# A change to a kernel

A Trainium2 kernel in raw Bass. Each change is traced through the code before it is run; then its result is given, and at the end why.

## The inputs

The reference program's inputs, by name, type and shape:

~~~text
L0_attn_x: float32 [8, 1024, 256]
L0_attn_W_in: float32 [256, 512]
L0_attn_b_in: float32 [512]
L0_attn_conv_w: float32 [256, 1, 4]
L0_attn_conv_b: float32 [256]
L0_attn_W_bc: float32 [256, 32]
L0_attn_b_bc: float32 [32]
L0_attn_W_dt: float32 [256, 256]
L0_attn_b_dt: float32 [256]
L0_attn_A_log: float32 [256, 16]
L0_attn_D: float32 [256]
L0_attn_W_out: float32 [256, 256]
L0_attn_b_out: float32 [256]
L0_attn_ln_g: float32 [256]
L0_attn_ln_b: float32 [256]
L0_ffn_ln_g: float32 [256]
L0_ffn_ln_b: float32 [256]
L0_ffn_aw1: float32 [256, 1024]
L0_ffn_ab1: float32 [1024]
L0_ffn_aw2: float32 [1024, 256]
L0_ffn_ab2: float32 [256]
L0_ffn_gate_w: float32 [256, 6]
L0_ffn_gate_b: float32 [6]
L0_ffn_ew1: float32 [6, 256, 512]
L0_ffn_eb1: float32 [6, 512]
L0_ffn_ew2: float32 [6, 512, 256]
L0_ffn_eb2: float32 [6, 256]
L0_ffn_gens: float32 [4, 256, 256]
L0_ffn_gc_w: float32 [512, 1]
L0_ffn_gc_b: float32 [1]
L0_c: float32 [8, 256]
L0_wmod: float32 [256, 1536]
~~~

## The kernel

This version passes the check below. Parts that the changes do not touch are left out, as marked.

~~~python
import concourse.bass as bass
from concourse import mybir
from contextlib import ExitStack
from math import factorial
f32 = mybir.dt.float32
f16 = mybir.dt.float16
bf16 = mybir.dt.bfloat16
ALU = mybir.AluOpType
ACT = mybir.ActivationFunctionType
AX = mybir.AxisListType.X
def build_adaln_mamba_moe(nc, a, out):
    NB, T, D = a["L0_attn_x"].shape
    NS = a["L0_attn_A_log"].shape[1]
    NE, _, H = a["L0_ffn_ew1"].shape
    HA = a["L0_ffn_aw1"].shape[1]
    P = 128
    KD = D // P
    CH = 512
    NT = CH // P
    CPB = T // CH
    NC = NB * CPB
    TAPS = a["L0_attn_conv_w"].shape[2]
    MA = HA // P
    ME = H // P
    MT = MA + NE * ME
    NOUT = NT + NE * NT
    D1 = D + 1
    RING = 6
    WS = 64.0
    EPS = 1e-5
    SQUARINGS = 4
    TAYLOR = 12
    NROT = a["L0_ffn_gens"].shape[0]
    assert CPB == 2 and KD == 2 and NT == 4 and NS == 16 and ME == 4 and MA == 8
    ctx = ExitStack()
    with ctx:
        def sb(name, shape, dt=f32):
            return ctx.enter_context(nc.sbuf_tensor(name, shape, dt))
        def pb(name, shape=(P, 512), dt=f32):
            return ctx.enter_context(nc.psum_tensor(name, list(shape), dt))
        def sem(name):
            return ctx.enter_context(nc.semaphore(name))
# ... lines 43 to 46 left out
        w1h = sb("w1h", [P, KD, MT * P], f16)
        w1l = sb("w1l", [P, KD, MT * P], f16)
        w2 = sb("w2", [P, MT, D1])
        gate_w = sb("gate_w", [P, KD, NE])
        b1 = sb("b1", [P, MT])
        b_in = sb("b_in", [P, 4])
        b_gh = sb("b_gh", [P, KD])
# ... lines 54 to 56 left out
        b_bc = sb("b_bc", [P, 1])
# ... lines 58 to 64 left out
        ab2_bc = sb("ab2_bc", [P, D1])
        gate_b_bc = sb("gate_b_bc", [P, NE])
        gcb_half = sb("gcb_half", [P, 1])
        eb2r = sb("eb2r", [NE, D1])
        ident = sb("ident", [P, P])
        sel = sb("sel", [P, 2 * NS], bf16)
        before = sb("before", [P, NE, NE])
        after = sb("after", [P, NE, NE])
        neg_half = sb("neg_half", [P, NT])
        eps = sb("eps", [P, NT])
        spare = sb("spare", [P, 1])
        ring = sb("ring", [P, RING, KD, CH])
        u = sb("u", [P, KD, CH])
        xin = sb("xin", [P, NT, D])
        xr = sb("xr", [P, 2, NT, D])
        res = sb("res", [P, NT, D])
# ... lines 81 to 83 left out
        th = sb("th", [P, KD, CH])
        sg = sb("sg", [P, KD, CH])
        bcs = sb("bcs", [P, 2, CH], bf16)
        bcf = sb("bcf", [P, CH])
        dt = sb("dt", [P, KD, CH])
        dtx = sb("dtx", [P, 2, KD, CH])
        xnT = sb("xnT", [P, KD, CH])
        xnh = sb("xnh", [P, KD, CH], f16)
        xnl = sb("xnl", [P, KD, CH], f16)
        rows = sb("rows", [P, 5, D])
        gb_fin = sb("gb_fin", [P, D])
        hid = sb("hid", [P, 2, ME, CH])
        ab = sb("ab", [P, NT, D1])
        na = sb("na", [P, NT, D1])
        y = sb("y", [P, KD, CH])
        state = sb("state", [P, NS, KD])
        st_f = sb("st_f", [P, NT, 6]); mv_f = sb("mv_f", [P, NT, 2]); rs_f = sb("rs_f", [P, NT])
        st_b = sb("st_b", [P, NT, 6]); mv_b = sb("mv_b", [P, NT, 2]); rs_b = sb("rs_b", [P, NT])
        lg = sb("lg", [P, NT, NE]); lgm = sb("lgm", [P, NT, 1]); lgs = sb("lgs", [P, NT, 1])
        rk = sb("rk", [P, NT, NE, NE]); rk2 = sb("rk2", [P, NT, NE, NE]); rsum = sb("rsum", [P, NT, NE])
        wE = sb("wE", [P, NT, NE])
        wT = bcf[0:NE, :]
        zs = sb("zs", [P, NT, 1])
        gt = sb("gt", [P, NT, 1])
        bcp = [pb(f"bcp{i}") for i in range(3)]
        hp = [pb(f"hp{i}") for i in range(2)]
        ep = [pb(f"ep{i}") for i in range(2)]
        misc = pb("misc")
# ... lines 112 to 117 left out
        s_ex_pe = sem("s_ex_pe"); s_ex_v = sem("s_ex_v"); s_ex_a = sem("s_ex_a"); s_v0 = sem("s_v0"); s_ex_q = sem("s_ex_q")
        s_v_pe = sem("s_v_pe"); s_v_ev = sem("s_v_ev")
        s_rt_pe = sem("s_rt_pe"); s_rt_ev = sem("s_rt_ev"); s_r_pe = sem("s_r_pe"); s_r_ev = sem("s_r_ev")
        s_aw = sem("s_aw")
        s_x_in = sem("s_x_in"); s_xr_in = [sem(f"s_xr_in{q}") for q in range(2)]; s_rows_in = sem("s_rows_in"); s_gbf_in = sem("s_gbf_in")
        s_out = sem("s_out")
        s_f_stat = sem("s_f_stat"); s_f_rstd = sem("s_f_rstd"); s_f_hat = sem("s_f_hat"); s_f_t = sem("s_f_t")
# ... lines 125 to 129 left out
        s_hc = sem("s_hc"); s_y = sem("s_y"); s_yinit = sem("s_yinit"); s_y2 = sem("s_y2")
        s_o_pe = sem("s_o_pe"); s_res = sem("s_res"); s_b_stat = sem("s_b_stat"); s_b_rstd = sem("s_b_rstd")
        s_b_hat = sem("s_b_hat"); s_x1 = sem("s_x1"); s_h2 = sem("s_h2"); s_base = sem("s_base")
        s_x_t = sem("s_x_t"); s_xn = sem("s_xn"); s_xnl = sem("s_xnl")
        s_lg_pe = sem("s_lg_pe"); s_rt = sem("s_rt"); s_rexp = sem("s_rexp"); s_w = sem("s_w")
        s_wt_pe = sem("s_wt_pe"); s_wt = sem("s_wt"); s_n_pe = sem("s_n_pe"); s_na = sem("s_na")
        s_hid = sem("s_hid"); s_gelu = sem("s_gelu"); s_eo = sem("s_eo"); s_eo_ev = sem("s_eo_ev")
        s_zs = sem("s_zs"); s_gate = sem("s_gate"); s_wsum = sem("s_wsum"); s_gth4 = sem("s_gth4"); s_mix = sem("s_mix"); s_fin = sem("s_fin")
        rows_dram = nc.dram_tensor("mod_rows", (NB, 5 * D), f32, kind="Internal").ap()
        PLACE = [[n % RING for n in range(NS)], [4, 5, 0, 1, 2, 3, 4, 5, 0, 1, 4, 5, 2, 3, 4, 5]]
        def place_before(q, n):
            return next(m for m in range(n - 1, -NS - 1, -1) if PLACE[q if m >= 0 else 1 - q][m % NS] == PLACE[q][n])
        def on(c):
            return not isinstance(c, int) or 0 <= c < NC
        def wait(eng, s, value):
            if not isinstance(value, int) or value > 0:
                eng.wait_ge(s, value)
# ... lines 147 to 162 left out
        LOOP = True
        LOOP0, LOOP1 = 2, (NC - 2) // 2
        MISC = [("logits", -2, s_rt, 5, 1), ("o0", -1, s_res, 2, 1), ("o1", -1, s_res, 2, 2),
# ... lines 166 to 169 left out
        MISC_AT = {m[0]: i for i, m in enumerate(MISC)}
        def misc_free(eng, use, s):
            for back in range(1, 3 * len(MISC)):
                i = MISC_AT[use] - back
                steps_ago = -(i // len(MISC))
                _, delta, done, per, idx = MISC[i % len(MISC)]
                c = s - steps_ago + delta
                if on(c):
                    eng.wait_ge(done, per * c + idx)
                    return
# ... lines 180 to 182 left out
        def xm(i, slot):
            n = i * 6 + slot
            return (w1f + [hidf])[n // 8][:, n % 8, :].rearrange("p (k c) -> p k c", k=KD)
        eye = xnT[:, 0, :].rearrange("p (k c) -> p k c", k=KD)
        ex_bank = [hp[0], hp[1], ep[0], ep[1]]
        ROUNDS = [("T", 0, 0, 1), ("P", 1, 0, 2), ("P", 2, 1, 3), ("P", 1, 2, 4), ("P", 3, 4, 4), ("P", 3, 4, 4),
                  ("P", 3, 4, 4)]
        V_ROUNDS = (3, 4, 5, 6)
# ... lines 191 to 193 left out
        def round_taken(rd, i):
            by_v = rd in V_ROUNDS
            return (s_ex_v if by_v else s_ex_a), NROT * sum((q in V_ROUNDS) == by_v for q in range(rd)) + i + 1
        def setup_round(s, n):
            if s == -1 and n % 2 == 0:
                return n // 2
            if s == 0 and n % 2 == 0 and 8 + n // 2 < len(ROUNDS):
                return 8 + n // 2
            return None
        assert len(ROUNDS) == 16
        PAIRS = (MT - MA) // 2
# ... lines 205 to 213 left out
        prow2 = sg[0:NB, 0, 0:D]
        sign = sg[0:NB, 1, 0:2 * D].rearrange("p (r c) -> p r c", r=2)
        aw_tmp = res
        g1_bc = na[:, 2, 0:D]
        eb2T = na[:, 3, 0:KD * NE].rearrange("p (k e) -> p k e", k=KD)
        V = [ab[:, 0:KD, :], na[:, 0:KD, :]]
        rT = [hid[:, 1, i, :].rearrange("p (t k c) -> p t k c", t=2, k=KD) for i in range(2)]
        c_tay = [1.0 / factorial(j) for j in range(TAYLOR + 1)]
        SC = 2.0 ** -SQUARINGS
        W1_SLOT0 = 5
        def tok(c_half, b):
            return lambda t: t[b, c_half * CH:(c_half + 1) * CH, :].rearrange("(t p) d -> p t d", p=P)
        block = ctx.enter_context(nc.Block())
        @block.sync
        def _(sp):
            X = a["L0_attn_x"]
            n_mod = [0]
            def ld(s, dst, src):
                sp.dma_start(dst, src).then_inc(s, 16)
            colk = lambda v: v.rearrange("(k p) -> p k", p=P)
            with nc.allow_non_contiguous_dma(reason="small parameters, once"):
# ... lines 235 to 266 left out
                ld(s_ld_ffn, V[0][:, :, D:D1], a["L0_ffn_gc_w"][D:2 * D, :].rearrange("(k p) o -> p k o", p=P))
                for k in range(KD):
                    ld(s_ld_ffn, eb2T[:, k, :], a["L0_ffn_eb2"][:, k * P:(k + 1) * P].rearrange("e p -> p e"))
                ld(s_ld_ffn, w2[:, 0:MA, 0:D], a["L0_ffn_aw2"].rearrange("(m p) d -> p m d", p=P))
                for e in range(NE):
                    ld(s_ld_ffn, w2[:, MA + e * ME:MA + (e + 1) * ME, 0:D],
                       a["L0_ffn_ew2"][e].rearrange("(m p) d -> p m d", p=P))
# ... lines 274 to 280 left out
            def load_piece(j):
                src = a["L0_ffn_aw1"][:, j * H:(j + 1) * H] if j < 2 else a["L0_ffn_ew1"][j - 2]
                sp.dma_start(stage[j % 2], src.rearrange("(k p) n -> p k n", p=P)).then_inc(s_ld_stage[j % 2], 16)
            def step(it, r):
                s = 2 * it + r
                batch = lambda d: it + (r + d) // 2
                par = lambda d: (r + d) % 2
                if on(s - 1):
                    wait(sp, s_fin, 2 * (s - 2))
                    sp.dma_start(xr[:, par(-1), :, :], tok(par(-1), batch(-1))(X)).then_inc(s_xr_in[par(-1)], 16)
                if isinstance(s, int) and s == 1:
                    sp.wait_ge(s_v_ev, 2 * NROT)
                    load_piece(0)
                    load_piece(1)
                if on(s - 3) and r == 0 and on(s - 2):
                    wait(sp, s_fin, 2 * (s - 2))
                    sp.dma_start(gb_fin[:], rows_dram[batch(-2), 4 * D:5 * D].partition_broadcast(P))\
                        .then_inc(s_gbf_in, 16)
                if on(s + 2):
                    wait(sp, s_f_t, 2 * (s + 2))
                    sp.dma_start(xin[:], tok(par(2), batch(2))(X)).then_inc(s_x_in, 16)
                if isinstance(s, int) and s == 1:
                    for j in range(2, MT // ME):
                        sp.wait_ge(s_hi, j - 1)
                        sp.wait_ge(s_lo, j - 1)
                        load_piece(j)
                if r == 0 and on(s - 1) and on(s):
                    wait(sp, s_base, 2 * (s - 1) + 2)
                    sp.dma_start(rows[:], rows_dram[batch(0), :].partition_broadcast(P)
                                 .rearrange("p (r c) -> p r c", r=5)).then_inc(s_rows_in, 16)
            run_steps(sp, step)
        N_LD_MOD = 16 * (1 + KD + 2)
        N_LD_ATTN = 16 * (2 + 8 + 8)
        N_LD_FFN = 16 * (10 + KD + 1 + NE)
        @block.gpsimd
        def _(g):
            G = nc.gpsimd
# ... lines 318 to 335 left out
            def rstd(mv, rs, ready, value, done, per_c):
                g.wait_ge(ready, value)
                G.tensor_tensor(rs[:], mv[:, :, 1], eps[:], ALU.add).then_inc(done, 1)
                g.wait_ge(done, per_c + 1)
                G.tensor_tensor(rs[:], rs[:], neg_half[:], ALU.pow).then_inc(done, 1)
            tmp_rows = xnT[:, :, :].rearrange("p k c -> p (k c)").rearrange("p (t d) -> p t d", t=NT)
            def row(r):
                return rows[:, r:r + 1, :].to_broadcast([P, NT, D])
            g.wait_ge(s_ld_attn, N_LD_ATTN)
            g.wait_ge(s_rows_out, 32)
            def step(it, r):
                s = 2 * it + r
                par = lambda d: (r + d) % 2
                for n in range(NS):
# ... lines 350 to 366 left out
                        else:
                            g.wait_ge(s_y, i)
                        G.tensor_tensor(y[:], y[:], ring[:, PLACE[par(0)][n], :, :], ALU.add).then_inc(s_y, 1)
                    if n == 0 and on(s + 1):
                        rstd(mv_f, rs_f, s_f_stat, 8 * (s + 1) + 8, s_f_rstd, 2 * (s + 1))
                    if n == 2 and on(s - 3):
                        c = s - 3
# ... lines 374 to 380 left out
                    if on(s - 1):
                        c = s - 1
                        X = xr[:, par(-1), :, :]
# ... lines 384 to 421 left out
        def _(pe):
            M = nc.tensor.matmul
            TR = nc.tensor.transpose
# ... lines 425 to 467 left out
            R = V[NROT % 2]
            def fold_round(j):
# ... lines 470 to 473 left out
                    last.then_inc(s_r_pe, 1)
                if j < PAIRS:
                    if j == 1:
                        pe.wait_ge(s_r_ev, 1)
                    if j >= 2:
                        pe.wait_ge(s_rt_ev, j - 1)
                    for t in range(2):
# ... lines 481 to 484 left out
                if j >= 1:
                    jj = j - 1
                    pe.wait_ge(s_rt_ev, jj + 1)
                    for t in range(2):
                        if jj >= 1:
                            pe.wait_ge(s_r_ev, 2 * (jj - 1) + t + 2)
                        for k in range(KD):
                            last = M(ep[t][:, 0:D1], rT[jj % 2][:, t, k, :], R[:, k, :], start=(k == 0), stop=(k == KD - 1))
                        last.then_inc(s_r_pe, 1)
            def setup(s, n):
                rd = setup_round(s, n)
                if rd is not None:
                    exp_round(rd)
                if s == 1 and n < NROT:
                    chain_round(n)
                if s == 1 and n >= NROT - 1:
                    fold_round(n - NROT + 1)
# ... lines 502 to 504 left out
            def spread(c, n, j, q):
                i = 2 * n + j
                prev = i - 3 if i >= 3 else {0: 30, 1: 31, 2: 29}[i] - 2 * NS
                wait(pe, s_hc if prev % 2 else s_dbx, NS * c + prev // 2 + 1)
                M(bcp[i % 3][:], sel[:, j * NS + n:j * NS + n + 1].to_broadcast([P, P]), bcs[:, q, :],
                  start=True, stop=True).then_inc(s_bb, 1)
            def step(it, r):
# ... lines 512 to 589 left out
                def second(o):
                    j0, nk, t = (0, MA, o) if o < NT else (2 + (o - NT) // NT, ME, (o - NT) % NT)
                    wait(pe, s_eo_ev, NOUT * m + o - 1)
                    if o == 0 and isinstance(m, int) and m == 0:
                        pe.wait_ge(s_aw, 6)
                        pe.wait_ge(s_r_ev, MT - MA + 1)
                    pe.wait_ge(s_gelu, MT * m + ME * j0 + nk)
                    for kk in range(nk):
                        last = M(ep[o % 2][:, 0:D1], hid[:, (j0 + kk // ME) % 2, kk % ME, t * P:(t + 1) * P],
                                 w2[:, ME * j0 + kk, :], start=(kk == 0), stop=(kk == nk - 1))
                    last.then_inc(s_eo, 1)
                before_main = {0: ["logits"], 1: ["o0"], 2: ["o1"], 3: ["t0"], 4: ["wt"], 5: ["n0"], 6: ["n3"],
                               7: ["g0"], 8: ["g1"], 10: ["bc"], 12: ["d0"], 14: ["x0"]}
                amid = {3: ["t1"], 4: ["j0"], 5: ["n1"], 6: ["j1"], 12: ["d1"], 14: ["x1"]}
                at_end = {5: ["n2"]}
                def smalls(uses):
                    for use in uses:
                        if on(s + MISC[MISC_AT[use]][1]):
                            small(use)
# ... lines 609 to 640 left out
        def _(act):
            A = nc.scalar.activation
# ... lines 643 to 651 left out
            def setup(s, n):
# ... lines 653 to 660 left out
                if s == 0 and n == 0:
                    act.wait_ge(s_ld_ffn, N_LD_FFN)
                    A(gcb_half[:], gcb_half[:], ACT.Copy, scale=0.5).then_inc(s_par_a, 1)
                if s == 1 and n < NROT:
                    for m in range(KD):
                        act.wait_ge(s_v_pe, 2 * n + m + 1)
                        A(V[(n + 1) % 2][:, m, :], ep[m][:, 0:D1], ACT.Copy).then_inc(s_v_ev, 1)
                if s == 1 and n >= NROT - 1:
                    j = n - NROT + 1
                    if j == 0:
                        act.wait_ge(s_r_pe, 1)
                        A(eb2r[:], hp[1][0:NE, 0:D1], ACT.Copy).then_inc(s_r_ev, 1)
                    if j < PAIRS:
                        act.wait_ge(s_rt_pe, j + 1)
                        if j >= 2:
# ... lines 676 to 678 left out
                    if j >= 1:
                        for t in range(2):
                            kt = 2 * (j - 1) + t
                            act.wait_ge(s_r_pe, kt + 2)
                            A(w2[:, MA + kt, :], ep[t][:, 0:D1], ACT.Copy).then_inc(s_r_ev, 1)
                j = n - W1_SLOT0
                if s == 1 and 0 <= j < MT // ME:
                    act.wait_ge(s_ld_stage[j % 2], 16 * (j // 2 + 1))
                    A(w1h[:, :, j * H:(j + 1) * H], stage[j % 2], ACT.Copy, scale=WS).then_inc(s_hi, 1)
            def exps(c, n, q):
                for k in range(KD):
                    if k == 0:
                        act.wait_ge(s_dt, 2 * c + 2)
                        wait(act, s_y, NS * c + place_before(q, n) + 1)
                    A(ring[:, PLACE[q][n], k, :], dt[:, k, :], ACT.Exp, scale=neg_a[:, k, n:n + 1]).then_inc(s_dA, 1)
            def step(it, r):
# ... lines 695 to 697 left out
                def small(use):
# ... lines 699 to 720 left out
                        A(sg[:, k, :], misc[:], ACT.Identity, bias=b_gh[:, k:k + 1], scale=0.5).then_inc(s_gv, 1)
                    elif use == "wt":
                        act.wait_ge(s_wt_pe, m + 1)
                        wait(act, s_bcs, 4 * (sc + 1) if on(sc) else 0)
                        A(wT[:], misc[0:NE, :], ACT.Copy).then_inc(s_wt, 1)
                    elif use[0] == "n":
                        t = int(use[1])
                        act.wait_ge(s_n_pe, 4 * m + t + 1)
                        wait(act, s_out, 16 * m)
                        A(na[:, t, :], misc[:, 0:D1], ACT.Copy).then_inc(s_na, 1)
                    elif use == "bc":
                        act.wait_ge(s_bc_pe, f + 1)
                        wait(act, s_bcs, 4 * f)
                        A(bcf[:], misc[0:P, :], ACT.Identity, bias=b_bc[:]).then_inc(s_bcf, 1)
                    elif use in ("d0", "d1"):
                        k = int(use[1])
                        act.wait_ge(s_d_pe, 2 * f + k + 1)
# ... lines 738 to 751 left out
                def gelus(j, half):
                    if not on(m):
                        return
                    for mm in (2 * half, 2 * half + 1):
                        h = ME * j + mm
                        act.wait_ge(s_hid, MT * m + h + 1)
                        if h == 0 and isinstance(m, int) and m == 0:
                            act.wait_ge(s_lo, MT // ME)
                            act.wait_ge(s_r_pe, MT - MA + 1)
                        if mm == 0:
                            read = NOUT * m + (-NT * (1 - j) if j < 2 else NT if j < 4 else NT + NT * (j - 3))
                            wait(act, s_eo, read)
                        A(hid[:, j % 2, mm, :], hp[h % 2][:], ACT.Gelu, bias=b1[:, h:h + 1], scale=1.0 / WS)\
                            .then_inc(s_gelu, 1)
                def smalls(uses):
                    for use in uses:
                        if on(s + MISC[MISC_AT[use]][1]):
                            small(use)
# ... lines 770 to 773 left out
                for n in range(NS):
# ... lines 775 to 798 left out
                    smalls(at_end.get(n, []))
                    if n == 8 and on(f):
                        act.wait_ge(s_cv, 9 * f + 8)
                        A(th[:], xc[:], ACT.Tanh).then_inc(s_th, 1)
                    if n == 9 and on(sc):
                        if on(f):
                            act.wait_ge(s_xc, 2 * f + 2)
# ... lines 806 to 815 left out
        def _(v):
            V_ = nc.vector
# ... lines 818 to 851 left out
            def setup(s, n):
# ... lines 853 to 873 left out
                if s == 0 and n == 1:
                    v.wait_ge(s_ld_ffn, N_LD_FFN)
                    for h in range(2):
                        if h:
                            v.wait_ge(s_aw, 2)
                        V_.tensor_tensor(aw_tmp[:], w2[:, 4 * h:4 * h + 4, 0:D], g1_bc.unsqueeze(1).to_broadcast([P, 4, D]),
                                         ALU.mult).then_inc(s_aw, 1)
                        v.wait_ge(s_aw, 2 * h + 1)
                        V_.tensor_reduce(w2[:, 4 * h:4 * h + 4, D:D1], aw_tmp[:], AX, ALU.add).then_inc(s_aw, 1)
                    v.wait_ge(s_aw, 4)
                    V_.tensor_tensor(aw_tmp[:, 0, :], ab2_bc[:, 0:D], g1_bc, ALU.mult).then_inc(s_aw, 1)
                    v.wait_ge(s_aw, 5)
                    V_.tensor_reduce(ab2_bc[:, D:D1], aw_tmp[:, 0, :], AX, ALU.add).then_inc(s_aw, 1)
                    V_.tensor_copy(V[0][:, :, 0:D], eye).then_inc(s_v0, 1)
                j = n - W1_SLOT0
                if s == 1 and 0 <= j < MT // ME:
                    v.wait_ge(s_hi, j + 1)
                    V_.scalar_tensor_tensor(w1l[:, :, j * H:(j + 1) * H], stage[j % 2], WS, w1h[:, :, j * H:(j + 1) * H],
                                            ALU.mult, ALU.subtract).then_inc(s_lo, 1)
            def stats(src, st, mv, done, base):
                for t in range(NT):
                    V_.bn_stats(st[:, t, :], src[:, t, :]).then_inc(done, 1)
                v.wait_ge(done, base + NT)
                V_.memset(spare[:], 0.0)
                for t in range(NT):
                    V_.bn_aggr(mv[:, t, :], st[:, t, :]).then_inc(done, 1)
            def normalise(dst, src, mv, rs, done):
                for t in range(NT):
                    V_.tensor_scalar(dst[:, t, :], src[:, t, :], mv[:, t, 0:1], rs[:, t:t + 1], ALU.subtract, ALU.mult)\
                        .then_inc(done, 1)
            def step(it, r):
# ... lines 905 to 907 left out
                def take(oo):
                    if not on(m):
                        return
                    v.wait_ge(s_eo, NOUT * m + oo + 1)
                    bank = ep[oo % 2][:, 0:D1]
                    if oo < NT:
                        if oo == 0:
                            wait(v, s_mix, 5 * m)
                            if isinstance(m, int) and m == 0:
                                v.wait_ge(s_r_pe, MT - MA + 1)
                        V_.tensor_tensor(ab[:, oo, :], bank, ab2_bc[:], ALU.add).then_inc(s_eo_ev, 1)
                    else:
                        e, t = (oo - NT) // NT, (oo - NT) % NT
                        if e == 0:
                            v.wait_ge(s_na, 4 * m + t + 1)
                        else:
                            v.wait_ge(s_eo_ev, NOUT * m + oo - NT + 1)
                        V_.scalar_tensor_tensor(na[:, t, :], bank, wE[:, t, e:e + 1], na[:, t, :], ALU.mult, ALU.add)\
                            .then_inc(s_eo_ev, 1)
                for n in range(NS):
                    grp, i = n // 4, n % 4
                    outs = [] if i < 2 else [None, 2 * (i - 2), None, 2 * (i - 2) + 1] if grp == 0 else \
                        [NT + NT * (2 * grp + i - 4) + t for t in range(NT)]
                    def take_at(pos):
                        if outs and outs[pos] is not None:
                            take(outs[pos])
                    if n == 0 and on(o):
                        v.wait_ge(s_eo_ev, NOUT * o + NOUT)
                        V_.tensor_tensor(zs[:], ab[:, :, D:D1], na[:, :, D:D1], ALU.add).then_inc(s_zs, 1)
                        V_.tensor_tensor(na[:, :, 0:D], na[:, :, 0:D], ab[:, :, 0:D], ALU.subtract).then_inc(s_mix, 1)
                    if on(sc):
                        base = 2 * NS * sc + 2 * n
                        bi, ci = 2 * NS * sc + 2 * n + 1, 2 * NS * sc + 2 * n + 2
                        v.wait_ge(s_bb, bi)
                        if n == 0:
                            v.wait_ge(s_dtx, 2 * sc + 2)
                        wait(v, s_scan, base)
                        V_.tensor_tensor(u[:], dtx[:, par(0), :, :], bcp[(2 * n) % 3][:].unsqueeze(1).to_broadcast([P, KD, CH]),
                                         ALU.mult).then_inc(s_dbx, 1)
                    take_at(0)
                    if on(sc):
                        slot_ = ring[:, PLACE[par(0)][n], :, :]
                        for k in range(KD):
                            v.wait_ge(s_dA, base + k + 1)
                            v.wait_ge(s_dbx, NS * sc + n + 1)
                            V_.tensor_tensor_scan(slot_[:, k, :], slot_[:, k, :], u[:, k, :],
                                                  0.0 if par(0) == 0 else state[:, n, k:k + 1], ALU.mult, ALU.add)\
                                .then_inc(s_scan, 1)
                            take_at(1 + k)
                        if par(0) == 0:
                            v.wait_ge(s_scan, base + 2)
                            V_.tensor_copy(state[:, n, :], slot_[:, :, CH - 1]).then_inc(s_tail, 1)
# ... lines 960 to 963 left out
                        V_.tensor_tensor(slot_, slot_, bcp[(2 * n + 1) % 3][:].unsqueeze(1).to_broadcast([P, KD, CH]),
                                         ALU.mult).then_inc(s_hc, 1)
                    else:
                        take_at(1)
                        take_at(2)
                    take_at(3)
                    if n == 0:
                        if on(f):
                            v.wait_ge(s_x_in, 16 * (f + 1))
                            stats(xin, st_f, mv_f, s_f_stat, 8 * f)
                        if on(m):
                            v.wait_ge(s_lg_pe, m + 1)
                            V_.tensor_tensor(lg[:], misc[:, 0:8 * NT].rearrange("p (t e) -> p t e", t=NT)[:, :, 0:NE],
                                             gate_b_bc[:].unsqueeze(1).to_broadcast([P, NT, NE]), ALU.add)\
                                .then_inc(s_rt, 1)
                            v.wait_ge(s_rt, 5 * m + 1)
                            other = lg[:].unsqueeze(2).to_broadcast([P, NT, NE, NE])
                            mine = lg[:].unsqueeze(3).to_broadcast([P, NT, NE, NE])
                            V_.tensor_tensor(rk[:], other, mine, ALU.is_ge)
                            V_.tensor_tensor(rk2[:], other, mine, ALU.is_gt)
# ... lines 984 to 1015 left out
                    if n == 3 and on(m):
# ... lines 1017 to 1021 left out
                        v.wait_ge(s_wsum, m + 1)
                        V_.reciprocal(lgs[:], lgs[:]).then_inc(s_w, 1)
                        v.wait_ge(s_w, 3 * m + 2)
                        V_.tensor_tensor(wE[:], wE[:], lgs[:].to_broadcast([P, NT, NE]), ALU.mult).then_inc(s_w, 1)
                    if n == 4 and on(b):
                        v.wait_ge(s_b_rstd, 6 * b + 2)
                        normalise(res, res, mv_b, rs_b, s_b_hat)
# ... lines 1029 to 1068 left out
                    if n == 11:
# ... lines 1070 to 1072 left out
                        if on(f):
                            v.wait_ge(s_bcf, f + 1)
                            q = par(1)
                            V_.tensor_copy(bcs[:, q, :], bcf[:]).then_inc(s_bcs, 1)
                            v.wait_ge(s_bcs, 4 * f + 1)
                            V_.tensor_tensor(bcf[P // 2:P, :], bcf[P // 2:P, :], bcs[P // 2:P, q, :], ALU.subtract)\
                                .then_inc(s_bcs, 1)
# ... lines 1080 to 1096 left out
def kernel(**inputs):
# ... lines 1098 to 1103 left out
    for name, value in inputs.items():
        arr = _np.ascontiguousarray(value)
        arrays[f"in_{name}_dram"] = arr
        args[name] = nc.dram_tensor(f"in_{name}_dram", arr.shape, _mybir.dt.from_np(arr.dtype), kind="ExternalInput").ap()
    shape = inputs["L0_attn_x"].shape
    out = nc.dram_tensor("out_0_dram", shape, _mybir.dt.float32, kind="ExternalOutput").ap()
# ... lines 1110 to 1113 left out
~~~

## The check

Each version is built for the chip and then run in the instruction-level simulator with its race detector on. The run must end, and the outputs must be finite and agree with the reference within bounds. A version can fail by a data race, a semaphore race, a deadlock, NaN or inf, wrong values, a read of memory that it has not written, or a refusal by the build. The simulator fills memory that was never written with NaN and refuses most reads of bytes that still belong to an earlier tile. The race detector takes semaphore waits and drains, with what follows from them, as order. Queue order serves between TensorE's matmuls and transposes, except in the row-tile case below; on another engine it does not order a compute instruction's write after an earlier compute instruction's read, whatever the distance. It also counts as data races, when nothing orders them, two engines on one PSUM bank and 32-partition quadrant, reads included; two matmuls from different row tiles of one tiling mode into one bank and quadrant; and two Pool instructions in which different Q7 cores both read or both write the same 16 partitions, the cores being counted from each operand's start partition. A wait on an engine's compute instruction covers its earlier compute instructions. Most reads of SBUF or PSUM bytes last written under another tensor's name are refused, padding included.

## Change 1, to the kernel above

~~~diff
--- before.py
+++ after.py
@@ -26,6 +26,7 @@
     NOUT = NT + NE * NT
     D1 = D + 1
     RING = 6
+    FULL = 3
     WS = 64.0
     EPS = 1e-5
     SQUARINGS = 4
@@ -47,6 +48,8 @@
         w1h = sb("w1h", [P, KD, MT * P], f16)
         w1l = sb("w1l", [P, KD, MT * P], f16)
         w2 = sb("w2", [P, MT, D1])
+        w2_16 = w2[:, :, :].bitcast(f16)
+        w2h, w2l = w2_16[:, :, 0:D1], w2_16[:, :, D1:2 * D1]
         gate_w = sb("gate_w", [P, KD, NE])
         b1 = sb("b1", [P, MT])
         b_in = sb("b_in", [P, 4])
@@ -73,8 +76,9 @@
         neg_half = sb("neg_half", [P, NT])
         eps = sb("eps", [P, NT])
         spare = sb("spare", [P, 1])
+        spare8 = sb("spare8", [P, MA, 1])
         ring = sb("ring", [P, RING, KD, CH])
-        u = sb("u", [P, KD, CH])
+        u = sb("u", [P, CH])
         xin = sb("xin", [P, NT, D])
         xr = sb("xr", [P, 2, NT, D])
         res = sb("res", [P, NT, D])
@@ -84,7 +88,7 @@
         th = sb("th", [P, KD, CH])
         sg = sb("sg", [P, KD, CH])
         bcs = sb("bcs", [P, 2, CH], bf16)
-        bcf = sb("bcf", [P, CH])
+        bcf = xin[:, 0:2, :].rearrange("p t d -> p (t d)")
         dt = sb("dt", [P, KD, CH])
         dtx = sb("dtx", [P, 2, KD, CH])
         xnT = sb("xnT", [P, KD, CH])
@@ -93,6 +97,9 @@
         rows = sb("rows", [P, 5, D])
         gb_fin = sb("gb_fin", [P, D])
         hid = sb("hid", [P, 2, ME, CH])
+        hidh = hid[:, 0, :, :].bitcast(f16).rearrange("p m (l c) -> p (m l) c", l=2).rearrange("p (j m) c -> p j m c", j=2)
+        hidl = hid[:, 1, :, :].bitcast(f16).rearrange("p m (l c) -> p (m l) c", l=2).rearrange("p (j m) c -> p j m c", j=2)
+        full = sb("full", [P, FULL, CH])
         ab = sb("ab", [P, NT, D1])
         na = sb("na", [P, NT, D1])
         y = sb("y", [P, KD, CH])
@@ -100,9 +107,10 @@
         st_f = sb("st_f", [P, NT, 6]); mv_f = sb("mv_f", [P, NT, 2]); rs_f = sb("rs_f", [P, NT])
         st_b = sb("st_b", [P, NT, 6]); mv_b = sb("mv_b", [P, NT, 2]); rs_b = sb("rs_b", [P, NT])
         lg = sb("lg", [P, NT, NE]); lgm = sb("lgm", [P, NT, 1]); lgs = sb("lgs", [P, NT, 1])
-        rk = sb("rk", [P, NT, NE, NE]); rk2 = sb("rk2", [P, NT, NE, NE]); rsum = sb("rsum", [P, NT, NE])
+        rk, rk2 = [th[:, k, 0:NT * NE * NE].rearrange("p (t i j) -> p t i j", t=NT, i=NE) for k in range(KD)]
+        rsum = sb("rsum", [P, NT, NE])
         wE = sb("wE", [P, NT, NE])
-        wT = bcf[0:NE, :]
+        wT = xin[0:NE, 2:4, :].rearrange("p t d -> p (t d)")
         zs = sb("zs", [P, NT, 1])
         gt = sb("gt", [P, NT, 1])
         bcp = [pb(f"bcp{i}") for i in range(3)]
@@ -118,6 +126,7 @@
         s_ex_pe = sem("s_ex_pe"); s_ex_v = sem("s_ex_v"); s_ex_a = sem("s_ex_a"); s_v0 = sem("s_v0"); s_ex_q = sem("s_ex_q")
         s_v_pe = sem("s_v_pe"); s_v_ev = sem("s_v_ev")
         s_rt_pe = sem("s_rt_pe"); s_rt_ev = sem("s_rt_ev"); s_r_pe = sem("s_r_pe"); s_r_ev = sem("s_r_ev")
+        s_r_hi = sem("s_r_hi"); s_eb2 = sem("s_eb2"); s_aw_hi = sem("s_aw_hi")
         s_aw = sem("s_aw")
         s_x_in = sem("s_x_in"); s_xr_in = [sem(f"s_xr_in{q}") for q in range(2)]; s_rows_in = sem("s_rows_in"); s_gbf_in = sem("s_gbf_in")
         s_out = sem("s_out")
@@ -133,7 +142,7 @@
         s_x_t = sem("s_x_t"); s_xn = sem("s_xn"); s_xnl = sem("s_xnl")
         s_lg_pe = sem("s_lg_pe"); s_rt = sem("s_rt"); s_rexp = sem("s_rexp"); s_w = sem("s_w")
         s_wt_pe = sem("s_wt_pe"); s_wt = sem("s_wt"); s_n_pe = sem("s_n_pe"); s_na = sem("s_na")
-        s_hid = sem("s_hid"); s_gelu = sem("s_gelu"); s_eo = sem("s_eo"); s_eo_ev = sem("s_eo_ev")
+        s_hid = sem("s_hid"); s_gelu = sem("s_gelu"); s_hlo_v = sem("s_hlo_v"); s_hlo_p = sem("s_hlo_p"); s_eo = sem("s_eo"); s_eo_ev = sem("s_eo_ev")
         s_zs = sem("s_zs"); s_gate = sem("s_gate"); s_wsum = sem("s_wsum"); s_gth4 = sem("s_gth4"); s_mix = sem("s_mix"); s_fin = sem("s_fin")
         rows_dram = nc.dram_tensor("mod_rows", (NB, 5 * D), f32, kind="Internal").ap()
         PLACE = [[n % RING for n in range(NS)], [4, 5, 0, 1, 2, 3, 4, 5, 0, 1, 4, 5, 2, 3, 4, 5]]
@@ -214,6 +223,8 @@
         prow2 = sg[0:NB, 0, 0:D]
         sign = sg[0:NB, 1, 0:2 * D].rearrange("p (r c) -> p r c", r=2)
         aw_tmp = res
+        aw = xr[:, :, :, :].rearrange("p a t d -> p (a t) d")
+        aw_col = spare8
         g1_bc = na[:, 2, 0:D]
         eb2T = na[:, 3, 0:KD * NE].rearrange("p (k e) -> p k e", k=KD)
         V = [ab[:, 0:KD, :], na[:, 0:KD, :]]
@@ -267,7 +278,7 @@
                 ld(s_ld_ffn, V[0][:, :, D:D1], a["L0_ffn_gc_w"][D:2 * D, :].rearrange("(k p) o -> p k o", p=P))
                 for k in range(KD):
                     ld(s_ld_ffn, eb2T[:, k, :], a["L0_ffn_eb2"][:, k * P:(k + 1) * P].rearrange("e p -> p e"))
-                ld(s_ld_ffn, w2[:, 0:MA, 0:D], a["L0_ffn_aw2"].rearrange("(m p) d -> p m d", p=P))
+                ld(s_ld_ffn, aw, a["L0_ffn_aw2"].rearrange("(m p) d -> p m d", p=P))
                 for e in range(NE):
                     ld(s_ld_ffn, w2[:, MA + e * ME:MA + (e + 1) * ME, 0:D],
                        a["L0_ffn_ew2"][e].rearrange("(m p) d -> p m d", p=P))
@@ -287,6 +298,8 @@
                 par = lambda d: (r + d) % 2
                 if on(s - 1):
                     wait(sp, s_fin, 2 * (s - 2))
+                    if isinstance(s, int) and s == 1:
+                        sp.wait_ge(s_aw, 8)
                     sp.dma_start(xr[:, par(-1), :, :], tok(par(-1), batch(-1))(X)).then_inc(s_xr_in[par(-1)], 16)
                 if isinstance(s, int) and s == 1:
                     sp.wait_ge(s_v_ev, 2 * NROT)
@@ -298,6 +311,9 @@
                         .then_inc(s_gbf_in, 16)
                 if on(s + 2):
                     wait(sp, s_f_t, 2 * (s + 2))
+                    wait(sp, s_bcs, 4 * (s + 2))
+                    if on(s - 2):
+                        wait(sp, s_n_pe, 4 * (s - 1))
                     sp.dma_start(xin[:], tok(par(2), batch(2))(X)).then_inc(s_x_in, 16)
                 if isinstance(s, int) and s == 1:
                     for j in range(2, MT // ME):
@@ -341,6 +357,10 @@
             tmp_rows = xnT[:, :, :].rearrange("p k c -> p (k c)").rearrange("p (t d) -> p t d", t=NT)
             def row(r):
                 return rows[:, r:r + 1, :].to_broadcast([P, NT, D])
+            def hidden_low(m, h):
+                g.wait_ge(s_gelu, MT * m + h + 1)
+                G.tensor_tensor(hidl[:, h // ME % 2, h % ME, :], full[:, h % FULL, :], hidh[:, h // ME % 2, h % ME, :],
+                                ALU.subtract).then_inc(s_hlo_p, 1)
             g.wait_ge(s_ld_attn, N_LD_ATTN)
             g.wait_ge(s_rows_out, 32)
             def step(it, r):
@@ -367,6 +387,9 @@
                         else:
                             g.wait_ge(s_y, i)
                         G.tensor_tensor(y[:], y[:], ring[:, PLACE[par(0)][n], :, :], ALU.add).then_inc(s_y, 1)
+                    if on(s - 2) and n % 4 < 2:
+                        hidden_low(s - 2, ME * (2 * (n // 4) + n % 4) + 1)
+                        hidden_low(s - 2, ME * (2 * (n // 4) + n % 4) + 3)
                     if n == 0 and on(s + 1):
                         rstd(mv_f, rs_f, s_f_stat, 8 * (s + 1) + 8, s_f_rstd, 2 * (s + 1))
                     if n == 2 and on(s - 3):
@@ -474,7 +497,7 @@
                     last.then_inc(s_r_pe, 1)
                 if j < PAIRS:
                     if j == 1:
-                        pe.wait_ge(s_r_ev, 1)
+                        pe.wait_ge(s_eb2, 1)
                     if j >= 2:
                         pe.wait_ge(s_rt_ev, j - 1)
                     for t in range(2):
@@ -487,7 +510,7 @@
                     pe.wait_ge(s_rt_ev, jj + 1)
                     for t in range(2):
                         if jj >= 1:
-                            pe.wait_ge(s_r_ev, 2 * (jj - 1) + t + 2)
+                            pe.wait_ge(s_r_ev, 2 * (jj - 1) + t + 1)
                         for k in range(KD):
                             last = M(ep[t][:, 0:D1], rT[jj % 2][:, t, k, :], R[:, k, :], start=(k == 0), stop=(k == KD - 1))
                         last.then_inc(s_r_pe, 1)
@@ -505,7 +528,10 @@
             def spread(c, n, j, q):
                 i = 2 * n + j
                 prev = i - 3 if i >= 3 else {0: 30, 1: 31, 2: 29}[i] - 2 * NS
-                wait(pe, s_hc if prev % 2 else s_dbx, NS * c + prev // 2 + 1)
+                if prev % 2:
+                    wait(pe, s_hc, NS * c + prev // 2 + 1)
+                else:
+                    wait(pe, s_dbx, 2 * NS * c + 2 * (prev // 2) + 2)
                 M(bcp[i % 3][:], sel[:, j * NS + n:j * NS + n + 1].to_broadcast([P, P]), bcs[:, q, :],
                   start=True, stop=True).then_inc(s_bb, 1)
             def step(it, r):
@@ -591,12 +617,15 @@
                     j0, nk, t = (0, MA, o) if o < NT else (2 + (o - NT) // NT, ME, (o - NT) % NT)
                     wait(pe, s_eo_ev, NOUT * m + o - 1)
                     if o == 0 and isinstance(m, int) and m == 0:
-                        pe.wait_ge(s_aw, 6)
-                        pe.wait_ge(s_r_ev, MT - MA + 1)
-                    pe.wait_ge(s_gelu, MT * m + ME * j0 + nk)
+                        pe.wait_ge(s_aw, 8)
+                        pe.wait_ge(s_r_ev, MT - MA)
+                    pe.wait_ge(s_hlo_v, MT // 2 * m + (ME * j0 + nk) // 2)
+                    pe.wait_ge(s_hlo_p, MT // 2 * m + (ME * j0 + nk) // 2)
                     for kk in range(nk):
-                        last = M(ep[o % 2][:, 0:D1], hid[:, (j0 + kk // ME) % 2, kk % ME, t * P:(t + 1) * P],
-                                 w2[:, ME * j0 + kk, :], start=(kk == 0), stop=(kk == nk - 1))
+                        hs = lambda w: w[:, (j0 + kk // ME) % 2, kk % ME, t * P:(t + 1) * P]
+                        for n, (hpart, wpart) in enumerate(((hidh, w2h), (hidh, w2l), (hidl, w2h))):
+                            last = M(ep[o % 2][:, 0:D1], hs(hpart), wpart[:, ME * j0 + kk, :],
+                                     start=(kk == 0 and n == 0), stop=(kk == nk - 1 and n == 2))
                     last.then_inc(s_eo, 1)
                 before_main = {0: ["logits"], 1: ["o0"], 2: ["o1"], 3: ["t0"], 4: ["wt"], 5: ["n0"], 6: ["n3"],
                                7: ["g0"], 8: ["g1"], 10: ["bc"], 12: ["d0"], 14: ["x0"]}
@@ -661,6 +690,10 @@
                 if s == 0 and n == 0:
                     act.wait_ge(s_ld_ffn, N_LD_FFN)
                     A(gcb_half[:], gcb_half[:], ACT.Copy, scale=0.5).then_inc(s_par_a, 1)
+                if s == 0 and n == 1:
+                    act.wait_ge(s_aw, 6)
+                    A(w2h[:, 0:MA, 0:D], aw, ACT.Copy, scale=WS).then_inc(s_aw_hi, 1)
+                    A(w2h[:, 0:MA, D:D1], aw_col[:], ACT.Copy, scale=WS).then_inc(s_aw_hi, 1)
                 if s == 1 and n < NROT:
                     for m in range(KD):
                         act.wait_ge(s_v_pe, 2 * n + m + 1)
@@ -669,7 +702,7 @@
                     j = n - NROT + 1
                     if j == 0:
                         act.wait_ge(s_r_pe, 1)
-                        A(eb2r[:], hp[1][0:NE, 0:D1], ACT.Copy).then_inc(s_r_ev, 1)
+                        A(eb2r[:], hp[1][0:NE, 0:D1], ACT.Copy, scale=WS).then_inc(s_eb2, 1)
                     if j < PAIRS:
                         act.wait_ge(s_rt_pe, j + 1)
                         if j >= 2:
@@ -680,7 +713,7 @@
                         for t in range(2):
                             kt = 2 * (j - 1) + t
                             act.wait_ge(s_r_pe, kt + 2)
-                            A(w2[:, MA + kt, :], ep[t][:, 0:D1], ACT.Copy).then_inc(s_r_ev, 1)
+                            A(w2h[:, MA + kt, :], ep[t][:, 0:D1], ACT.Copy, scale=WS).then_inc(s_r_hi, 1)
                 j = n - W1_SLOT0
                 if s == 1 and 0 <= j < MT // ME:
                     act.wait_ge(s_ld_stage[j % 2], 16 * (j // 2 + 1))
@@ -721,8 +754,8 @@
                         A(sg[:, k, :], misc[:], ACT.Identity, bias=b_gh[:, k:k + 1], scale=0.5).then_inc(s_gv, 1)
                     elif use == "wt":
                         act.wait_ge(s_wt_pe, m + 1)
-                        wait(act, s_bcs, 4 * (sc + 1) if on(sc) else 0)
-                        A(wT[:], misc[0:NE, :], ACT.Copy).then_inc(s_wt, 1)
+                        wait(act, s_f_t, 2 * (f + 1) if on(f) else 2 * NC)
+                        A(wT, misc[0:NE, :], ACT.Copy).then_inc(s_wt, 1)
                     elif use[0] == "n":
                         t = int(use[1])
                         act.wait_ge(s_n_pe, 4 * m + t + 1)
@@ -730,8 +763,8 @@
                         A(na[:, t, :], misc[:, 0:D1], ACT.Copy).then_inc(s_na, 1)
                     elif use == "bc":
                         act.wait_ge(s_bc_pe, f + 1)
-                        wait(act, s_bcs, 4 * f)
-                        A(bcf[:], misc[0:P, :], ACT.Identity, bias=b_bc[:]).then_inc(s_bcf, 1)
+                        act.wait_ge(s_f_t, 2 * f + 2)
+                        A(bcf, misc[0:P, :], ACT.Identity, bias=b_bc[:]).then_inc(s_bcf, 1)
                     elif use in ("d0", "d1"):
                         k = int(use[1])
                         act.wait_ge(s_d_pe, 2 * f + k + 1)
@@ -758,10 +791,12 @@
                         if h == 0 and isinstance(m, int) and m == 0:
                             act.wait_ge(s_lo, MT // ME)
                             act.wait_ge(s_r_pe, MT - MA + 1)
+                        wait(act, s_hlo_p if h % 2 == 0 else s_hlo_v, MT // 2 * m + (h - FULL) // 2 + 1)
                         if mm == 0:
                             read = NOUT * m + (-NT * (1 - j) if j < 2 else NT if j < 4 else NT + NT * (j - 3))
                             wait(act, s_eo, read)
-                        A(hid[:, j % 2, mm, :], hp[h % 2][:], ACT.Gelu, bias=b1[:, h:h + 1], scale=1.0 / WS)\
+                        A(full[:, h % FULL, :], hp[h % 2][:], ACT.Gelu, bias=b1[:, h:h + 1], scale=1.0 / WS)
+                        A(hidh[:, j % 2, mm, :], hp[h % 2][:], ACT.Gelu, bias=b1[:, h:h + 1], scale=1.0 / WS)\
                             .then_inc(s_gelu, 1)
                 def smalls(uses):
                     for use in uses:
@@ -799,6 +834,8 @@
                     smalls(at_end.get(n, []))
                     if n == 8 and on(f):
                         act.wait_ge(s_cv, 9 * f + 8)
+                        if on(m):
+                            act.wait_ge(s_rt, 5 * m + 5)
                         A(th[:], xc[:], ACT.Tanh).then_inc(s_th, 1)
                     if n == 9 and on(sc):
                         if on(f):
@@ -876,15 +913,25 @@
                     for h in range(2):
                         if h:
                             v.wait_ge(s_aw, 2)
-                        V_.tensor_tensor(aw_tmp[:], w2[:, 4 * h:4 * h + 4, 0:D], g1_bc.unsqueeze(1).to_broadcast([P, 4, D]),
+                        V_.tensor_tensor(aw_tmp[:], aw[:, 4 * h:4 * h + 4, :], g1_bc.unsqueeze(1).to_broadcast([P, 4, D]),
                                          ALU.mult).then_inc(s_aw, 1)
                         v.wait_ge(s_aw, 2 * h + 1)
-                        V_.tensor_reduce(w2[:, 4 * h:4 * h + 4, D:D1], aw_tmp[:], AX, ALU.add).then_inc(s_aw, 1)
+                        V_.tensor_reduce(aw_col[:, 4 * h:4 * h + 4, :], aw_tmp[:], AX, ALU.add).then_inc(s_aw, 1)
                     v.wait_ge(s_aw, 4)
                     V_.tensor_tensor(aw_tmp[:, 0, :], ab2_bc[:, 0:D], g1_bc, ALU.mult).then_inc(s_aw, 1)
                     v.wait_ge(s_aw, 5)
                     V_.tensor_reduce(ab2_bc[:, D:D1], aw_tmp[:, 0, :], AX, ALU.add).then_inc(s_aw, 1)
                     V_.tensor_copy(V[0][:, :, 0:D], eye).then_inc(s_v0, 1)
+                    v.wait_ge(s_aw_hi, 2)
+                    V_.scalar_tensor_tensor(w2l[:, 0:MA, 0:D], aw, WS, w2h[:, 0:MA, 0:D], ALU.mult, ALU.subtract)\
+                        .then_inc(s_aw, 1)
+                    V_.scalar_tensor_tensor(w2l[:, 0:MA, D:D1], aw_col[:], WS, w2h[:, 0:MA, D:D1], ALU.mult, ALU.subtract)\
+                        .then_inc(s_aw, 1)
+                if s == 1 and n >= NROT:
+                    for kt in range(2 * (n - NROT), min(2 * (n - NROT) + 2, MT - MA)):
+                        v.wait_ge(s_r_hi, kt + 1)
+                        V_.scalar_tensor_tensor(w2l[:, MA + kt, :], ep[kt % 2][:, 0:D1], WS, w2h[:, MA + kt, :],
+                                                ALU.mult, ALU.subtract).then_inc(s_r_ev, 1)
                 j = n - W1_SLOT0
                 if s == 1 and 0 <= j < MT // ME:
                     v.wait_ge(s_hi, j + 1)
@@ -915,7 +962,7 @@
                             wait(v, s_mix, 5 * m)
                             if isinstance(m, int) and m == 0:
                                 v.wait_ge(s_r_pe, MT - MA + 1)
-                        V_.tensor_tensor(ab[:, oo, :], bank, ab2_bc[:], ALU.add).then_inc(s_eo_ev, 1)
+                        V_.scalar_tensor_tensor(ab[:, oo, :], bank, 1.0 / WS, ab2_bc[:], ALU.mult, ALU.add).then_inc(s_eo_ev, 1)
                     else:
                         e, t = (oo - NT) // NT, (oo - NT) % NT
                         if e == 0:
@@ -924,6 +971,10 @@
                             v.wait_ge(s_eo_ev, NOUT * m + oo - NT + 1)
                         V_.scalar_tensor_tensor(na[:, t, :], bank, wE[:, t, e:e + 1], na[:, t, :], ALU.mult, ALU.add)\
                             .then_inc(s_eo_ev, 1)
+                def hidden_low(h):
+                    v.wait_ge(s_gelu, MT * m + h + 1)
+                    V_.tensor_tensor(hidl[:, h // ME % 2, h % ME, :], full[:, h % FULL, :], hidh[:, h // ME % 2, h % ME, :],
+                                     ALU.subtract).then_inc(s_hlo_v, 1)
                 for n in range(NS):
                     grp, i = n // 4, n % 4
                     outs = [] if i < 2 else [None, 2 * (i - 2), None, 2 * (i - 2) + 1] if grp == 0 else \
@@ -931,6 +982,8 @@
                     def take_at(pos):
                         if outs and outs[pos] is not None:
                             take(outs[pos])
+                        if i < 2 and on(m) and pos in (1, 3):
+                            hidden_low(ME * (2 * grp + i) + pos - 1)
                     if n == 0 and on(o):
                         v.wait_ge(s_eo_ev, NOUT * o + NOUT)
                         V_.tensor_tensor(zs[:], ab[:, :, D:D1], na[:, :, D:D1], ALU.add).then_inc(s_zs, 1)
@@ -941,19 +994,17 @@
                         v.wait_ge(s_bb, bi)
                         if n == 0:
                             v.wait_ge(s_dtx, 2 * sc + 2)
-                        wait(v, s_scan, base)
-                        V_.tensor_tensor(u[:], dtx[:, par(0), :, :], bcp[(2 * n) % 3][:].unsqueeze(1).to_broadcast([P, KD, CH]),
-                                         ALU.mult).then_inc(s_dbx, 1)
-                    take_at(0)
-                    if on(sc):
                         slot_ = ring[:, PLACE[par(0)][n], :, :]
                         for k in range(KD):
+                            wait(v, s_scan, base + k)
+                            V_.tensor_tensor(u[:], dtx[:, par(0), k, :], bcp[(2 * n) % 3][:], ALU.mult).then_inc(s_dbx, 1)
+                            take_at(2 * k)
                             v.wait_ge(s_dA, base + k + 1)
-                            v.wait_ge(s_dbx, NS * sc + n + 1)
-                            V_.tensor_tensor_scan(slot_[:, k, :], slot_[:, k, :], u[:, k, :],
+                            v.wait_ge(s_dbx, base + k + 1)
+                            V_.tensor_tensor_scan(slot_[:, k, :], slot_[:, k, :], u[:],
                                                   0.0 if par(0) == 0 else state[:, n, k:k + 1], ALU.mult, ALU.add)\
                                 .then_inc(s_scan, 1)
-                            take_at(1 + k)
+                            take_at(2 * k + 1)
                         if par(0) == 0:
                             v.wait_ge(s_scan, base + 2)
                             V_.tensor_copy(state[:, n, :], slot_[:, :, CH - 1]).then_inc(s_tail, 1)
@@ -964,9 +1015,8 @@
                         V_.tensor_tensor(slot_, slot_, bcp[(2 * n + 1) % 3][:].unsqueeze(1).to_broadcast([P, KD, CH]),
                                          ALU.mult).then_inc(s_hc, 1)
                     else:
-                        take_at(1)
-                        take_at(2)
-                    take_at(3)
+                        for pos in range(4):
+                            take_at(pos)
                     if n == 0:
                         if on(f):
                             v.wait_ge(s_x_in, 16 * (f + 1))
@@ -977,6 +1027,8 @@
                                              gate_b_bc[:].unsqueeze(1).to_broadcast([P, NT, NE]), ALU.add)\
                                 .then_inc(s_rt, 1)
                             v.wait_ge(s_rt, 5 * m + 1)
+                            if on(sc):
+                                v.wait_ge(s_dt, 2 * sc + 2)
                             other = lg[:].unsqueeze(2).to_broadcast([P, NT, NE, NE])
                             mine = lg[:].unsqueeze(3).to_broadcast([P, NT, NE, NE])
                             V_.tensor_tensor(rk[:], other, mine, ALU.is_ge)
@@ -1022,7 +1074,8 @@
                         v.wait_ge(s_wsum, m + 1)
                         V_.reciprocal(lgs[:], lgs[:]).then_inc(s_w, 1)
                         v.wait_ge(s_w, 3 * m + 2)
-                        V_.tensor_tensor(wE[:], wE[:], lgs[:].to_broadcast([P, NT, NE]), ALU.mult).then_inc(s_w, 1)
+                        V_.scalar_tensor_tensor(wE[:], wE[:], 1.0 / WS, lgs[:].to_broadcast([P, NT, NE]), ALU.mult, ALU.mult)\
+                            .then_inc(s_w, 1)
                     if n == 4 and on(b):
                         v.wait_ge(s_b_rstd, 6 * b + 2)
                         normalise(res, res, mv_b, rs_b, s_b_hat)
@@ -1073,7 +1126,7 @@
                         if on(f):
                             v.wait_ge(s_bcf, f + 1)
                             q = par(1)
-                            V_.tensor_copy(bcs[:, q, :], bcf[:]).then_inc(s_bcs, 1)
+                            V_.tensor_copy(bcs[:, q, :], bcf).then_inc(s_bcs, 1)
                             v.wait_ge(s_bcs, 4 * f + 1)
                             V_.tensor_tensor(bcf[P // 2:P, :], bcf[P // 2:P, :], bcs[P // 2:P, q, :], ALU.subtract)\
                                 .then_inc(s_bcs, 1)
~~~

### Trace

1. The diff, in order:
- `FULL = 3`. `w2` gets f16 halves `w2h` and `w2l`. `spare8` and `full` are new. `u` shrinks to [P, CH].
- `bcf` becomes a view of `xin[:, 0:2]` and `wT` a view of `xin[0:NE, 2:4]`. `rk` and `rk2` move into `th`.
- `hidh` and `hidl` are f16 views of `hid[:, 0]` and `hid[:, 1]`.
- New semaphores: `s_r_hi`, `s_eb2`, `s_aw_hi`, `s_hlo_v`, `s_hlo_p`.
- `L0_ffn_aw2` is loaded into `aw`, a view of `xr`.
- SP: the `xr` load at s == 1 waits `s_aw` 8. The `xin` load also waits `s_bcs` 4(s+2) and `s_n_pe` 4(s-1).
- Pool: `hidden_low` for odd h.
- PE: the fold waits change, `spread` waits two `s_dbx` counts per n, and `second` makes three f16 matmuls per kk.
- ACT: `w2h` writes, `eb2r` scaled, `wt` and `bc` wait on `s_f_t`, gelu writes `full` and then `hidh`, and Tanh waits `s_rt`.
- V: `aw_col`, the `w2l` writes, `hidden_low` for even h, `u` written per k, `take_at` regrouped, and the 1/WS scalings.

2. Are the `w2` halves legal and in bounds? One row is 257 f32, or 514 f16. `w2h` takes 0..256 and `w2l` takes 257..513, which starts at byte 514. That is a multiple of 2, as the Trainium skill's SBUF page asks of a 2-byte operand. The views keep the name `w2`. In bounds and aligned.

3. Does the fold free its `ep` banks? `outs` reaches e = 5, so NE = 6, MT = 32 and PAIRS = 12. ACT's slots up to n = 15 give NROT = 4. For kt = 0, ACT waits `s_r_pe` 2, reads `ep[0]` and raises `s_r_hi` to 1. V then reads `ep[0]` and raises `s_r_ev` to 1. PE's kt = 2 has jj = 1, t = 0 and waits `s_r_ev` 1. The last, kt = 23, falls in slot n = 15 on both engines. ACT and V reads of one bank are ordered by `s_r_hi`.

4. Can `full[:, h % FULL]` be overwritten before it is read? Take m = 1. h = 0 waits `s_hlo_p` 16 + (-3)//2 + 1 = 15, and the old h = 29 is odd item 14, count 15. h = 1 waits `s_hlo_v` 16, which is h = 30. h = 3 waits `s_hlo_v` 17, which is h = 0 of this item. h = 31 waits `s_hlo_v` 31, which is h = 28. All match. The increment on the `hidh` write also covers the `full` write before it.

5. Is `hidh` overwritten while a low part is still computed from it? ACT waits `s_eo`, PE's `second` waits both `s_hlo_v` and `s_hlo_p` at MT//2·m + (ME·j0+nk)//2, and so both subtractions precede the matmul. Closed by that pair of waits.

6. Is `u` reused safely? For k = 0 and n = 0 V waits `s_scan` base, for k = 1 base + 1, and each scan waits `s_dbx` base + k + 1. `spread` with i = 3 has prev = 0 and waits 2·NS·c + 2, both products of n = 0. With i = 0, prev = -2 gives 2·NS·c. The counts agree. The k = 1 product now follows `take_at(1)`, so its cycle with PE depends on the order inside PE's step, which is left out. No finding is drawn.

7. Does `aw` in `xr` survive until its readers finish? ACT reads it before `s_aw_hi` 2, V waits that and raises `s_aw` to 7 and 8, and SP waits 8 before writing `xr[:, 0]`. Closed by `sp.wait_ge(s_aw, 8)`.

8. Is `xin` protected while it holds `bcf` and `wT`? The load of item s+2 waits `s_f_t` 2(s+2), `s_bcs` 4(s+2), and `s_n_pe` 4(s-1). These cover item s+1's `bcf` and item s-2's `wT`. No overwrite is open. The new waits do, however, hold SP much longer, and SP is one in-order stream, so what follows them must be checked.

9. What does SP issue after that load at s = 1? The order in `step` is: `xr` load, `load_piece(0)` and `load_piece(1)`, the `xin` load of item 3, and only then `for j in range(2, MT // ME)` with `load_piece(j)`. At s = 1 `on(3)` holds, since `LOOP0, LOOP1 = 2, (NC - 2) // 2` describes a run with loop trips beyond the first steps. SP therefore waits `s_bcs` 4·3 = 12 before it loads piece 2.

10. Who brings `s_bcs` to 12? V increments it four times per item f: the first two are printed under `if n == 11:` and `if on(f):`, with `v.wait_ge(s_bcs, 4 * f + 1)` between them. f is s + 1, as `s_x_in` 16(f+1) and `par(1)` agree. At s = 1, f = 2, and counts 9 to 12 belong to item 2. So 12 needs V to reach slot 11 of step 1, behind `v.wait_ge(s_bcf, f + 1)`, which is 3.

11. Can V reach slot 11 of step 1 without piece 2? `W1_SLOT0 = 5`. In `setup(1, 7)`, j = 2. ACT runs `act.wait_ge(s_ld_stage[0], 16 * (2 // 2 + 1))`, which is 32. Piece 0 gave only 16, and piece 2 is the next load on that semaphore. V in the same slot waits `s_hi` 3, which only ACT's piece 2 raises. Both engines stop at slot 7.

12. The cycle is SP on `s_bcs` 12, V in slot 7 on `s_hi` 3, ACT in slot 7 on `s_ld_stage[0]` 32, and that on SP's `load_piece(2)`. Was it open before? The earlier version waited only `s_f_t` 6 there. Its transposes t0 and t1 stand at slot 3 in PE's table, before slot 7. The cycle comes with the added line `wait(sp, s_bcs, 4 * (s + 2))`. The new `s_n_pe` wait is absent at s = 1, because s - 2 is negative.

13. Could another order avoid it? The waits are sequential within each engine's stream and no other printed increment lifts `s_bcs`. The calls to `setup` are left out, but V's slot 7 setup would have to come after its slot 11 work to escape, against its own slot argument.

14. Weighing: the buffer counts in steps 2 to 8 close. Step 12 is a cycle that every schedule meets in step 1, before any output exists. The possible order problem in step 6 is secondary. The forecast is a deadlock.

Verdict before the run: it deadlocks (chance of passing: 4 in 100).

### Result

The version deadlocked.

~~~text
DeadlockException: Deadlock detected!
simulate(): machine quiescent with 19 timeline(s) still parked — deadlock:
  Core 0: ACT waits for SP, SP waits for DVE, DVE waits for ACT.
  The program has branches, so an instruction said to be still to come may never run.
  Core 0: ACT is stuck at I-9840 (Activation, kernel.py:720): s_ld_stage0 (Sem103) is 16 and must be >= 32. SP I-121 (DMACopy, kernel.py:294) would add 16, but comes 2 instructions after I-118, where SP is stuck; 2 more instructions would add to it.
  Core 0: SP is stuck at I-118 (DMACopy, kernel.py:317): s_bcs (Sem149) is 8 an
~~~

## Trying a fix

Steps 9 to 12 found this. SP I-118 is the item 3 load wait, `s_bcs` 8 against step 10's 12; ACT holds `s_ld_stage0` at 16 against 32, step 11's piece 2. The message is cut before DVE's line. The repair issues pieces 2 to 7 before that wait.

~~~diff
--- before.py
+++ after.py
@@ -310,4 +310,9 @@
                     sp.dma_start(gb_fin[:], rows_dram[batch(-2), 4 * D:5 * D].partition_broadcast(P))\
                         .then_inc(s_gbf_in, 16)
+                if isinstance(s, int) and s == 1:
+                    for j in range(2, MT // ME):
+                        sp.wait_ge(s_hi, j - 1)
+                        sp.wait_ge(s_lo, j - 1)
+                        load_piece(j)
                 if on(s + 2):
                     wait(sp, s_f_t, 2 * (s + 2))
@@ -316,9 +321,4 @@
                         wait(sp, s_n_pe, 4 * (s - 1))
                     sp.dma_start(xin[:], tok(par(2), batch(2))(X)).then_inc(s_x_in, 16)
-                if isinstance(s, int) and s == 1:
-                    for j in range(2, MT // ME):
-                        sp.wait_ge(s_hi, j - 1)
-                        sp.wait_ge(s_lo, j - 1)
-                        load_piece(j)
                 if r == 0 and on(s - 1) and on(s):
                     wait(sp, s_base, 2 * (s - 1) + 2)
~~~

Piece 7 waits only `s_hi` 6 and `s_lo` 6, raised in slot 10, so every piece is issued before SP waits for slot 11. Item 3 of `xin` is first read in step 2, and all the guards on its overwrite remain. The rows load after it waits for nothing that needs it earlier. The main risk is a second cycle from the regrouped `take_at` calls against the left-out PE order, or a race in the new aliases. Chance of passing: 66 in 100.

The patched version passed the check.

The run confirms that the moved piece loop ends the deadlock and that no other fault fails the check; the patched version was not run on a chip. The patch cures the fault: every wait that stood before the `xin` load is kept, and at s == 1 the piece loop's waits on `s_hi` and `s_lo` now stand before it too. No overlap is given up, since the load could not start before slot 11 anyway.

## Why change 1 failed

The rule comes from the code and the message: each engine's instruction stream stops at an unmet wait, so a load placed behind that wait cannot help satisfy it.

Before the change, the wait in front of the piece loop asked only for transposes, which need no later piece of the weights.

A chip would hang too: the Trainium skill's page on debugging hangs names an unsatisfiable set of semaphore waits as a cause.

The trace in hindsight. Steps 9 to 12 decided it.

Step 4 is false where it says "All match". With m = 1, h = 0 writes slot 0. That slot's last user is h = 30 (30 % 3 = 0), read by V at `s_hlo_v` 16, yet the wait is on `s_hlo_p` 15, which is h = 29 in slot 2. Likewise h = 1 writes slot 1, last used by h = 31 (`s_hlo_p` 16), but waits on h = 30. The printed `s_hlo_p` and `s_hlo_v` waits beside these writes do not by themselves close the two. The patched version leaves them unchanged and passed, so an order in left-out lines probably covers them. Step 14 repeats the error where it says that the buffer counts in steps 2 to 8 close.

Step 9 rested on a guess for `on(3)`; SP being stuck there confirms it. Step 13 rested on the left-out `setup` calls. Step 6's doubt does not show in the patched version, which keeps those lines.

To carry over. When a change adds a semaphore wait to an engine's stream, list what is issued behind it, loads included, and check whether the engine that must raise that semaphore first needs any of it, directly or through another engine, one-time setup steps included. For a ring indexed by `h % FULL`, also check the slots across the item boundary when FULL does not divide the item's count.
